# A change to a kernel

A Trainium2 kernel in Tile for eight cores. Each change is traced through the code before it is run; then its result is given, and at the end why.

## The inputs

From the reference program:

~~~python
kernel_name = 'mk_adaln_d2_jaxref_r8_d7e0b1'
~~~

The reference program's inputs, by name, type and shape, before any split over the cores:

~~~text
L0_attn_x: bfloat16 [1, 2048, 128]
L0_attn_W_q: bfloat16 [128, 128]
L0_attn_W_dkv: bfloat16 [128, 32]
L0_attn_W_uk: bfloat16 [32, 128]
L0_attn_W_uv: bfloat16 [32, 128]
L0_attn_W_o: bfloat16 [128, 128]
L0_attn_ln_gamma: bfloat16 [32]
L0_attn_ln_beta: bfloat16 [32]
L0_ffn_Wr: bfloat16 [8, 128]
L0_ffn_W1: bfloat16 [8, 128, 512]
L0_ffn_W2: bfloat16 [8, 512, 128]
L0_c: bfloat16 [1, 128]
L0_wmod: bfloat16 [128, 768]
L1_attn_Wq: bfloat16 [16, 8, 8]
L1_attn_Wk: bfloat16 [16, 8, 8]
L1_attn_Wv: bfloat16 [16, 8, 8]
L1_attn_Wo: bfloat16 [128, 128]
L1_ffn_gate_w: bfloat16 [8, 128]
L1_ffn_expert_gate: bfloat16 [8, 352, 128]
L1_ffn_expert_up: bfloat16 [8, 352, 128]
L1_ffn_expert_down: bfloat16 [8, 128, 352]
L1_ffn_shared_gate: bfloat16 [352, 128]
L1_ffn_shared_up: bfloat16 [352, 128]
L1_ffn_shared_down: bfloat16 [128, 352]
L1_c: bfloat16 [1, 128]
L1_wmod: bfloat16 [128, 768]
~~~

## The kernel

This version passes the check below. Parts that the changes do not touch are left out, as marked.

~~~python
import math
from contextlib import ExitStack
import numpy as np
import concourse.bass as bass
import concourse.tile as tile
from concourse import mybir
FP32 = mybir.dt.float32
FP16 = mybir.dt.float16
BF16 = mybir.dt.bfloat16
U32 = mybir.dt.uint32
AF = mybir.ActivationFunctionType
ALU = mybir.AluOpType
AX = mybir.AxisListType
T, D, H, HD, NC = 2048, 128, 16, 8, 8
Q = T // NC
# ... lines 16 to 23 stand in the diff
    rope = np.zeros((NC, 128, 2, Q), np.float32)
    amask = np.zeros((NC, 128, 128), np.float16)
    col = np.zeros((NC, 128, 24), np.float32)
    for c in range(NC):
        pos = (8 * np.arange(Q) + c).astype(np.float32)
        for p in range(128):
            d = p % 16
            if d < 8:
                ang = (pos * inv[d % 4]).astype(np.float32)
                rope[c, p, 0] = np.cos(ang) * s4
                rope[c, p, 1] = np.sin(ang) * s4 * (-1.0 if d < 4 else 1.0)
        for k in range(128):
# ... lines 36 to 39 left out
        for p in range(128):
            col[c, p, (p // 16) % 4] = 1.0
            col[c, p, 4] = 1.0 if p % 16 == 8 else 0.0
        for c2 in range(NC):
            col[c, :, 8 + c2] = 1.0 if c2 < c else 0.0
            col[c, :, 16 + c2] = 0.0
    bmask = np.zeros((128, 2, 32), np.float16)
# ... lines 47 to 52 left out
    bd = np.zeros((128, 16), np.float32)
    for p in range(128):
        bd[p, p // 8] = 1.0
    thr = np.tile(512.0 * np.arange(9, dtype=np.float32)[None], (128, 1))
    iota8 = np.tile(np.arange(8, dtype=np.float32)[None], (128, 1))
    tri = (np.arange(128)[:, None] < np.arange(128)[None, :]).astype(np.float32)
    misc = np.concatenate([bd, thr, iota8, tri, np.eye(128, dtype=np.float32)], axis=1)
    return rope, amask, col, bmask.reshape(128, 64), misc
def kernel(tc, ins, outs):
    nc = tc.nc
    rope_np, amask_np, col_np, bmask_np, misc_np = _tables()
    rope_d = nc.inline_tensor(rope_np, name="c_rope")
    amask_d = nc.inline_tensor(amask_np, name="c_amask")
    col_d = nc.inline_tensor(col_np, name="c_col")
    bmask_d = nc.inline_tensor(bmask_np, name="c_bmask")
    misc_d = nc.inline_tensor(misc_np, name="c_misc")
    id16_d = nc.inline_tensor(np.eye(128, dtype=np.float16), name="c_id16")
    V, S, G, PE = nc.vector, nc.scalar, nc.gpsimd, nc.tensor
    pid = nc.sync.partition_id()
    with ExitStack() as st:
        wp = st.enter_context(tc.tile_pool(name="w", bufs=1))
        sp = st.enter_context(tc.tile_pool(name="s", bufs=2))
        def wt(shape, dt, name):
            return wp.tile(shape, dt, name=name)
        x = wt([128, 2, D], BF16, "x_in")
        nc.sync.dma_start(
            out=x[:],
            in_=ins["L0_attn_x"][:, :, :].rearrange("o (t i c) d -> (o c) i t d", t=2, i=128, c=8)[bass.ds(pid, 1)].rearrange(
# ... lines 81 to 83 left out
        misc = wt([128, 16 + 9 + 8 + 128 + 128], FP32, "misc")
        nc.scalar.dma_start(out=misc[:], in_=misc_d[:, :])
        bd, thr, iota8 = misc[:, 0:16], misc[:, 16:25], misc[:, 25:33]
        tri, idf = misc[:, 33:161], misc[:, 161:289]
        cvec = wt([128, 2], BF16, "cvec")
        for l in range(2):
            nc.scalar.dma_start(out=cvec[:, l : l + 1], in_=ins[f"L{l}_c"][:, :].rearrange("o d -> d o"))
        wmod = [None, None]
        wmod[0] = wt([128, 768], BF16, "wmod0")
        nc.scalar.dma_start(out=wmod[0][:], in_=ins["L0_wmod"][:, :])
        wdkv = wt([128, 32], BF16, "wdkv")
        nc.sync.dma_start(out=wdkv[:], in_=ins["L0_attn_W_dkv"][:, :])
        wuk = wt([32, 128], BF16, "wuk")
        nc.sync.dma_start(out=wuk[:], in_=ins["L0_attn_W_uk"][:, :])
        wuv = wt([32, 128], BF16, "wuv")
        nc.sync.dma_start(out=wuv[:], in_=ins["L0_attn_W_uv"][:, :])
        lng = wt([32, 2], BF16, "lng")
        nc.sync.dma_start(out=lng[:, 0:1], in_=ins["L0_attn_ln_gamma"][:].rearrange("(p o) -> p o", o=1))
        nc.sync.dma_start(out=lng[:, 1:2], in_=ins["L0_attn_ln_beta"][:].rearrange("(p o) -> p o", o=1))
        wq = wt([128, 128], BF16, "wq")
        nc.sync.dma_start(out=wq[:], in_=ins["L0_attn_W_q"][:, :])
        col = wt([128, 24], FP32, "col")
        nc.sync.dma_start(out=col[:], in_=col_d[:, :, :][bass.ds(pid, 1)].rearrange("o p f -> (o p) f"))
        rope = wt([128, 2, Q], FP32, "rope")
        nc.sync.dma_start(out=rope[:], in_=rope_d[:, :, :, :][bass.ds(pid, 1)].rearrange("o p a f -> (o p) a f"))
        am = wt([128, 128], FP16, "am")
        nc.sync.dma_start(out=am[:], in_=amask_d[:, :, :][bass.ds(pid, 1)].rearrange("o p f -> (o p) f"))
        bm = wt([128, 2, 32], FP16, "bm")
        nc.sync.dma_start(out=bm[:], in_=bmask_d[:, :].rearrange("p (a b) -> p a b", a=2))
        id16 = wt([128, 128], FP16, "id16")
        nc.scalar.dma_start(out=id16[:], in_=id16_d[:, :])
        wo = [wt([128, 128], BF16, f"wo{l}") for l in range(2)]
        nc.sync.dma_start(out=wo[0][:], in_=ins["L0_attn_W_o"][:, :])
        nc.sync.dma_start(out=wo[1][:], in_=ins["L1_attn_Wo"][:, :])
        wmod[1] = wt([128, 768], BF16, "wmod1")
        nc.sync.dma_start(out=wmod[1][:], in_=ins["L1_wmod"][:, :])
        wqkv1 = wt([128, 3, 8], BF16, "wqkv1")
        for j, n in enumerate("qkv"):
            nc.sync.dma_start(out=wqkv1[:, j], in_=ins[f"L1_attn_W{n}"][:, :, :].rearrange("h d e -> (h d) e"))
        rt = [wt([8, 128], BF16, f"rt{l}") for l in range(2)]
        nc.sync.dma_start(out=rt[0][:], in_=ins["L0_ffn_Wr"][:, :])
        nc.sync.dma_start(out=rt[1][:], in_=ins["L1_ffn_gate_w"][:, :])
        w1 = wt([128, 8, 512], BF16, "w1")
        w2 = wt([128, 8, 4, 128], BF16, "w2")
        for hh in range(2):
            es = slice(4 * hh, 4 * hh + 4)
            nc.sync.dma_start(out=w1[:, es], in_=ins["L0_ffn_W1"][es].rearrange("e d f -> d e f"))
        for hh in range(4):
            es = slice(2 * hh, 2 * hh + 2)
# ... lines 133 to 155 stand in the diff
        G.memset(wka[:], 0.0)
        for dst, src in ((wka, wuk), (wqa, wq)):
            sv = src[:].rearrange("p (f h d) -> p f h d", f=2, h=8)
            for f in range(2):
# ... lines 160 to 175 stand in the diff
            S.activation(c32[:, 1:2], c32[:, 0:1], AF.Exp, scale=-1.0)
            V.tensor_scalar(c32[:, 2:3], c32[:, 1:2], 1.0, None, ALU.add)
            V.reciprocal(c32[:, 3:4], c32[:, 2:3])
            cs = sp.tile([128, 128], FP16, name="cs")
            V.tensor_scalar(cs[:], c32[:, 0:1].to_broadcast([128, 128]), c32[:, 3:4], None, ALU.mult)
            mc = wt([128, 4], FP32, f"mc{l}")
            gr = wt([128, 2, 128], FP32, f"gr{l}")
            ps = pool.tile([128, 512], FP32, name="ps_m", tag="misc")
            for j, k in enumerate((0, 1, 3, 4)):
                PE.matmul(ps[:, j : j + 1], wmod[l][:, 128 * k : 128 * k + 128], cs[:, 0:1], start=True, stop=True)
            for j, k in enumerate((2, 5)):
                PE.matmul(ps[:, 128 + 128 * j : 256 + 128 * j], cs[:], wmod[l][:, 128 * k : 128 * k + 128], start=True, stop=True)
            V.tensor_copy(mc[:], ps[:, 0:4])
            for j in (1, 3):
                V.tensor_scalar(mc[:, j : j + 1], mc[:, j : j + 1], 1.0, None, ALU.add)
            graw = sp.tile([128, 2, 128], FP32, name="graw")
            V.tensor_copy(graw[:], ps[:, 128:384].rearrange("p (a b) -> p a b", a=2))
            sg = sp.tile([128, 2, 128], FP32, name="sgn")
            V.tensor_scalar(sg[:], graw[:], 0.0, 2.0, ALU.is_ge, ALU.mult)
            ng = sp.tile([128, 2, 128], FP32, name="nabs")
            V.tensor_scalar(ng[:], graw[:], -1.0, None, ALU.mult)
            V.tensor_tensor(ng[:], ng[:], graw[:], ALU.max)
            V.tensor_scalar(ng[:], ng[:], 0.25, None, ALU.max)
            V.scalar_tensor_tensor(gr[:], sg[:], -1.0, ng[:], ALU.add, ALU.mult)
            woa = wt([128, 128], FP16, f"woa{l}")
            V.tensor_tensor(woa[:], wo[l][:], gr[:, 0], ALU.mult)
            return mc, gr, woa
        def norm(src, name):
            n, f = src.shape[1], src.shape[2]
            bs = sp.tile([128, 2, 6], FP32, name="bs")
            mv = sp.tile([128, 2, 2], FP32, name="mv")
            for t in range(n):
# ... lines 208 to 216 stand in the diff
            return xn
        def ht(xn, mc, j, pool, want32=False):
            ps = pool.tile([128, 512], FP32, name="ps_t", tag="misc")
            for t in range(2):
                PE.transpose(ps[:, 128 * t : 128 * t + 128], xn[:, t], idf)
            h = sp.tile([128, Q], FP16, name="hT")
            S.activation(h[:], ps[:, 0:Q], AF.Identity, bias=mc[:, j : j + 1], scale=mc[:, j + 1 : j + 2])
            h32 = None
            if want32:
                h32 = sp.tile([128, Q], FP32, name="hT32")
                V.tensor_scalar(h32[:], ps[:, 0:Q], mc[:, j + 1 : j + 2], mc[:, j : j + 1], ALU.mult, ALU.add)
            return h, h32
        kv = wt([128, 3, 8, Q], FP16, "kv")
# ... lines 230 to 234 left out
        def gather(kmine, vmine):
            with tc.collective(replica_groups=GROUPS, shared_outs=[kv[:]], sems=2) as cc:
                s0, s1 = cc.sems
                cc.remote_dma_broadcast_einops(kv[:, 0:2], kmine[:], remote_sem=s0, repeat="R p h f -> S p h R f")
                cc.remote_dma_broadcast_einops(kv[:, 2], vmine[:], remote_sem=s1, repeat="R p f -> S p R f")
                cc.wait_inc(s0, 16, acquire=[kv[:, 0:2]])
                cc.wait_inc(s1, 16, acquire=[kv[:, 2]])
        def attention(qm, woa, xres, xname):
            with tc.tile_pool(name="ps_s", bufs=3, space=bass.MemoryType.PSUM) as pss, tc.tile_pool(
                name="ps_a", bufs=1, space=bass.MemoryType.PSUM
            ) as psa:
                acc = psa.tile([128, 2, 16, 9], FP32, name="acc")
                for bq in range(2):
                    tp = pss.tile([128, 2, 512], FP32, name="S")[:].rearrange("p a b -> p (a b)").bitcast(FP16)
                    for bb in range(8):
                        b = 8 * bq + bb
                        PE.transpose(tp[:, 128 * bb : 128 * bb + 128], kvf[:, 2, bass.ds(b, 128, 16)], id16[:])
                    src = tp[:, 0:1024].rearrange("p (b h d) -> p b h d", b=8, h=16)
                    S.activation(vv[:, 8 * bq : 8 * bq + 8, :, 0:8], src, AF.Copy)
                groups = [(f, i) for f in range(2) for i in range(4)]
                qe = {}
                def fill(f, i, p, q_ap):
                    ps = pss.tile([128, 2, 512], FP32, name="S")
                    w0 = Q - 32 * p
                    for e in range(2):
                        for g in range(2):
                            rows = slice(64 * g, 64 * g + 64)
                            b = 2 * p + e
                            PE.matmul(
                                ps[:, g, e * w0 : e * w0 + w0],
                                kvf[rows, f, bass.ds(b, 128, 16)],
                                q_ap[rows, 32 * p : Q],
                                start=(e == 0),
                                stop=False,
                                skip_group_check=True,
                            )
                    for g in range(2):
                        rows = slice(64 * g, 64 * g + 64)
                        PE.matmul(
                            ps[:, g, 0 : 2 * w0].rearrange("p (e w) -> p e w", e=2)[:, :, 0:32],
                            am[rows, :],
                            bm[rows],
                            start=False,
                            stop=True,
                            skip_group_check=True,
# ... lines 280 to 300 stand in the diff
                            PE.transpose(tp[:, t, g], mm[:, g, 128 * t : 128 * t + 128], id16[:])
# ... lines 302 to 307 stand in the diff
                    qe[n] = sp.tile([128, Q], FP16, name="qe")
                    V.tensor_tensor(qe[n][:].rearrange("p (t q) -> p t q", t=2), tq[:, 0], qm[:, f, i].rearrange("p (t q) -> p t q", t=2), ALU.add)
                def estep(n, p):
# ... lines 311 to 317 stand in the diff
                    pt = pts[n % 2]
                    for e in range(2):
                        b = 2 * p + e
                        for g in range(2):
                            h = 8 * f + 4 * g + i
                            for t in range(2):
                                if t == 0 and b >= 8:
                                    continue
                                PE.matmul(
                                    acc[:, t, h],
# ... lines 328 to 349 stand in the diff
                for t in range(2):
                    V.tensor_tensor(o[:, t], acc[:, t, :, 0:8], li[:, t].unsqueeze(2).to_broadcast([128, 16, 8]), ALU.mult)
                tp = psa.tile([128, 2, 2, 128], FP16, name="tp")
                for t in range(2):
                    PE.transpose(tp[:, 0, t], o[:, t].rearrange("p h d -> p (h d)"), id16[:])
                ot = sp.tile([128, 2, 128], FP16, name="ot")
                V.tensor_copy(ot[:], tp[:, 0])
                ps = pss.tile([128, 2, 512], FP32, name="S")
                for t in range(2):
                    PE.matmul(ps[:, 0, 128 * t : 128 * t + 128], ot[:, t], woa[:], start=True, stop=True)
                xo = wt([128, 2, D], FP32, xname)
                V.tensor_tensor(xo[:], ps[:, 0, 0:Q].rearrange("p (t d) -> p t d", t=2), xres[:], ALU.add)
                return xo
        def mask_q(qr, qm):
            for i in range(4):
                V.tensor_scalar(qm[:, :, i], qr[:], col[:, i : i + 1], None, ALU.mult)
        def top2(lg, name):
# ... lines 367 to 373 left out
            oh = sp.tile([128, 2, 2, 8], FP32, name=name)
            for k in range(2):
                for t in range(2):
                    V.tensor_scalar(oh[:, k, t], iota8, ixf[:, t, k : k + 1], None, ALU.is_equal)
            return oh, mx
        def router_w(l, pool):
            r16 = sp.tile([8, 128], FP32, name="r32")
            V.tensor_copy(r16[:], rt[l][:])
            ps = pool.tile([128, 512], FP32, name="ps_r", tag="misc")
            PE.transpose(ps[:, 0:8], r16[:], idf[0:8, 0:8])
            rT = wt([128, 8], FP32, f"rT{l}")
            V.tensor_copy(rT[:], ps[:, 0:8])
            return rT
        with tc.tile_pool(name="ps0", bufs=2, space=bass.MemoryType.PSUM) as p0:
# ... lines 388 to 390 left out
            pl = p0.tile([128, 512], FP32, name="pl", tag="misc")
            for t in range(2):
                PE.matmul(pl[:, 32 * t : 32 * t + 32], h[:, 128 * t : 128 * t + 128], wdkv[:], start=True, stop=True)
# ... lines 394 to 396 left out
            plt = p0.tile([128, 512], FP32, name="plt", tag="misc")
            for t in range(2):
                PE.transpose(plt[0:32, 128 * t : 128 * t + 128], latn[:, t], idf)
            lng32 = sp.tile([32, 2], FP32, name="lng32")
            V.tensor_copy(lng32[:], lng[:])
            latT = sp.tile([32, Q], FP16, name="latT")
            V.tensor_scalar(latT[:], plt[0:32, 0:Q], lng32[:, 0:1], lng32[:, 1:2], ALU.mult, ALU.add)
            def rope_proj(wa, src, out, addc):
                t1 = sp.tile([128, 2, Q], FP32, name="rp1")
                t2 = sp.tile([128, 2, Q], FP32, name="rp2")
                for a, tt in ((0, t1), (1, t2)):
                    pk = p0.tile([128, 512], FP32, name="pk", tag="misc")
                    for f in range(2):
                        PE.matmul(
                            pk[:, Q * f : Q * f + Q], wa[:, a, f].rearrange("p h d -> p (h d)"), src[:], start=True, stop=True
                        )
                    V.tensor_tensor(
                        tt[:],
                        pk[:].rearrange("p (f q) -> p f q", f=2),
                        rope[:, a].unsqueeze(1).to_broadcast([128, 2, Q]),
                        ALU.mult,
                    )
                if addc is None:
                    V.tensor_tensor(out[:], t1[:], t2[:], ALU.add)
                else:
                    for f in range(2):
                        V.scalar_tensor_tensor(perm(out[:, f]), unp(t1[:, f]), addc, unp(t2[:, f]), ALU.add, ALU.add)
            kmine = wt([128, 2, Q], FP16, "kmine")
            rope_proj(wka, latT, kmine, col[:, 4:5])
            pv = p0.tile([128, 512], FP32, name="pv", tag="misc")
            PE.matmul(pv[:, 0:Q], wuv[:], latT[:], start=True, stop=True)
            vmine = wt([128, Q], FP16, "vmine")
            S.activation(perm(vmine[:]), unp(pv[:, 0:Q]), AF.Copy)
            gather(kmine, vmine)
            qr = sp.tile([128, 2, Q], FP16, name="qr")
            rope_proj(wqa, h, qr, None)
            qm = wt([128, 2, 4, Q], FP16, "qm")
            mask_q(qr, qm)
            mc1, gr1, woa1 = silu_cols(1, p0)
            rT0 = router_w(0, p0)
            rT1 = router_w(1, p0)
        wbd = wt([128, 3, 2, 8, 16], BF16, "wbd")
        G.memset(wbd[:], 0.0)
        for j in range(3):
            for f in range(2):
                G.tensor_tensor(
                    wbd[:, j, f, :, 0:8],
                    wqkv1[:, j].unsqueeze(1).to_broadcast([128, 8, 8]),
# ... lines 445 to 450 stand in the diff
        gT = {}
        with tc.tile_pool(name="ps1", bufs=1, space=bass.MemoryType.PSUM) as p1:
            xn = norm(x1[:], "xn")
            h, h32 = ht(xn, mc0, 2, p1, want32=True)
            lgp = p1.tile([128, 512], FP32, name="lgp", tag="misc")
            for t in range(2):
                PE.matmul(lgp[:, 8 * t : 8 * t + 8], h32[:, 128 * t : 128 * t + 128], rT0[:], start=True, stop=True)
            lg = sp.tile([128, 2, 8], FP32, name="lg")
            V.tensor_copy(lg[:], lgp[:, 0:16].rearrange("p (t e) -> p t e", t=2))
            oh, mx = top2(lg, "oh0")
            ohs = sp.tile([128, 2, 8], FP32, name="ohs")
            V.tensor_tensor(ohs[:], oh[:, 0], oh[:, 1], ALU.add)
            oha = wt([128, 8, 2, 8], FP32, "oha")
            with tc.collective(replica_groups=GROUPS, shared_outs=[oha[:]], sems=1) as cc:
                cc.remote_dma_broadcast_einops(
                    oha[:].rearrange("p r t e -> p r (t e)"),
                    ohs[:].rearrange("p t e -> p (t e)"),
                    remote_sem=cc.sems[0],
                    repeat="R p f -> S p R f",
                )
                cc.wait_inc(cc.sems[0], 16, acquire=[oha[:]])
            wgt = sp.tile([128, 2, 2], FP32, name="wgt")
            dv = sp.tile([128, 2], FP32, name="dv")
            V.tensor_tensor(dv[:], mx[:, :, 1], mx[:, :, 0], ALU.subtract)
            S.activation(dv[:], dv[:], AF.Exp)
            ds1 = sp.tile([128, 2], FP32, name="ds1")
            V.tensor_scalar(ds1[:], dv[:], 1.0, None, ALU.add)
# ... lines 478 to 491 stand in the diff
                            yp[:, t, e],
                            act[:, c, 128 * t : 128 * t + 128],
                            w2[:, e, c],
                            start=(c == 0),
# ... lines 496 to 547 stand in the diff
        with tc.tile_pool(name="ps2", bufs=2, space=bass.MemoryType.PSUM) as p2:
            xn = norm(x2[:], "xn")
            h, _ = ht(xn, mc1, 0, p2)
            pk = p2.tile([128, 512], FP32, name="pk1", tag="misc")
            for f in range(2):
                PE.matmul(pk[:, Q * f : Q * f + Q], wbd[:, 1, f].rearrange("p h d -> p (h d)"), h[:], start=True, stop=True)
            for f in range(2):
                S.activation(perm(kmine[:, f]), unp(pk[:, Q * f : Q * f + Q]), AF.Identity, bias=col[:, 4:5])
            pv = p2.tile([128, 512], FP32, name="pv1", tag="misc")
            PE.matmul(pv[:, 0:Q], wvb[:].rearrange("p h d -> p (h d)"), h[:], start=True, stop=True)
            V.tensor_copy(perm(vmine[:]), unp(pv[:, 0:Q]))
            gather(kmine, vmine)
            pq = p2.tile([128, 512], FP32, name="pq1", tag="misc")
            for f in range(2):
                PE.matmul(pq[:, Q * f : Q * f + Q], wbd[:, 0, f].rearrange("p h d -> p (h d)"), h[:], start=True, stop=True)
# ... lines 563 to 587 stand in the diff
            h, h32 = ht(xn, mc1, 2, p3, want32=True)
            lgp = p3.tile([128, 512], FP32, name="lgp", tag="misc")
            for t in range(2):
                PE.matmul(lgp[:, 8 * t : 8 * t + 8], h32[:, 128 * t : 128 * t + 128], rT1[:], start=True, stop=True)
            lg = sp.tile([128, 2, 8], FP32, name="lg")
            V.tensor_copy(lg[:], lgp[:, 0:16].rearrange("p (t e) -> p t e", t=2))
            nmx = sp.tile([128, 2], FP32, name="nmx")
            V.tensor_reduce(nmx[:], lg[:], AX.X, ALU.max, negate=True)
            ex = sp.tile([128, 2, 8], FP32, name="ex")
            sm = sp.tile([128, 2], FP32, name="sm")
            for t in range(2):
                S.activation(ex[:, t], lg[:, t], AF.Exp, bias=nmx[:, t : t + 1])
            V.tensor_reduce(sm[:], ex[:], AX.X, ALU.add)
            V.reciprocal(sm[:], sm[:])
            for t in range(2):
                V.tensor_scalar(ex[:, t], ex[:, t], sm[:, t : t + 1], None, ALU.mult)
            oh, mx = top2(ex, "oh1")
            tw = sp.tile([128, 2], FP32, name="tw")
            V.scalar_tensor_tensor(tw[:], mx[:, :, 0], 1e-20, mx[:, :, 1], ALU.add, ALU.add)
            V.reciprocal(tw[:], tw[:])
            cw = sp.tile([128, 2, 9], FP32, name="cw1")
            G.memset(cw[:], 1.0)
            V.tensor_tensor(oh[:, 0], oh[:, 0], oh[:, 1], ALU.add)
            V.tensor_tensor(oh[:, 0], oh[:, 0], ex[:], ALU.mult)
# ... lines 612 to 638 stand in the diff
                        V.tensor_copy(ny[:], yp[:, t])
# ... lines 640 to 645 stand in the diff
                V.tensor_tensor(fin[:, t], yacc[t][:], x3[:, t], ALU.add)
            fall = wt([128, 2, 8, D], BF16, "fall")
            with tc.collective(replica_groups=GROUPS, shared_outs=[fall[:]], sems=1) as cc:
                cc.remote_dma_broadcast_einops(fall[:], fin[:], remote_sem=cc.sems[0], repeat="R p t f -> S p t R f")
                cc.wait_inc(cc.sems[0], 16, acquire=[fall[:]])
# ... lines 651 to 663 stand in the diff
~~~

## The check

Each version is built for the chip and then run in the instruction-level simulator with its race detector on. The run must end, and the outputs must be finite and agree with the reference within bounds. A version can fail by a data race, a semaphore race, a deadlock, NaN or inf, wrong values, a read of memory that it has not written, or a refusal by the build. The simulator fills memory that was never written with NaN and refuses most reads of bytes that still belong to an earlier tile. Tile gives a tile its slot at its first write; tiles of one tag take their slots in the order in which the code first writes them, while other ready work may be reordered; a deadlock over slots is found when the kernel is built. The race detector takes semaphore waits and drains, with what follows from them, as order. Queue order serves between TensorE's matmuls and transposes, except in the row-tile case below; on another engine it does not order a compute instruction's write after an earlier compute instruction's read, whatever the distance. It also counts as data races, when nothing orders them, two engines on one PSUM bank and 32-partition quadrant, reads included; two matmuls from different row tiles of one tiling mode into one bank and quadrant; and two Pool instructions in which different Q7 cores both read or both write the same 16 partitions, the cores being counted from each operand's start partition. A wait on an engine's compute instruction covers its earlier compute instructions. Most reads of SBUF or PSUM bytes last written under another tensor's name are refused, padding included.

## Change 1, to the kernel above

~~~diff
--- before.py
+++ after.py
@@ -16,8 +16,9 @@
 EPS = 1e-5
 GROUPS = [list(range(8))]
 BIG = -30000.0
+ALL = ("core_a", "core_b", "hbm")
 def input_shard_spec():
-    return {}
+    return {f"L1_ffn_expert_{n}": (ALL, None, None) for n in ("gate", "up", "down")}
 def _tables():
     inv = (1.0 / 10000.0 ** (np.arange(4, dtype=np.float32) / np.float32(4))).astype(np.float32)
     s4 = 8.0 ** -0.25
@@ -133,23 +134,15 @@
             nc.sync.dma_start(out=w2[:, es], in_=ins["L0_ffn_W2"][es].rearrange("e (c p) d -> p e c d", p=128))
         raw = {}
         for n in ("gate", "up"):
-            ra = wt([128, 9, 2, 128], BF16, f"raw_{n}a")
-            rb = wt([96, 9, 128], BF16, f"raw_{n}b")
-            we, wsd = ins[f"L1_ffn_expert_{n}"], ins[f"L1_ffn_shared_{n}"]
-            nc.sync.dma_start(out=ra[:, 0], in_=wsd[0:256, :].rearrange("(c p) d -> p c d", p=128))
-            nc.sync.dma_start(out=rb[:, 0], in_=wsd[256:352, :])
-            for hh in range(4):
-                es = slice(2 * hh, 2 * hh + 2)
-                for cc in range(2):
-                    nc.sync.dma_start(
-                        out=ra[:, 1 + 2 * hh : 3 + 2 * hh, cc],
-                        in_=we[es, 128 * cc : 128 * cc + 128].rearrange("e p d -> p e d"),
-                    )
-            nc.sync.dma_start(out=rb[:, 1:9], in_=we[:, 256:352].rearrange("e p d -> p e d"))
+            ra = wt([128, 2, 2, 128], BF16, f"raw_{n}a")
+            rb = wt([96, 2, 128], BF16, f"raw_{n}b")
+            for j, src in enumerate((ins[f"L1_ffn_shared_{n}"][:, :], ins[f"L1_ffn_expert_{n}"][0])):
+                nc.sync.dma_start(out=ra[:, j], in_=src[0:256, :].rearrange("(c p) d -> p c d", p=128))
+                nc.sync.dma_start(out=rb[:, j], in_=src[256:352, :])
             raw[n] = (ra, rb)
-        rdn = wt([128, 9, 352], BF16, "raw_down")
+        rdn = wt([128, 2, 352], BF16, "raw_down")
         nc.sync.dma_start(out=rdn[:, 0], in_=ins["L1_ffn_shared_down"][:, :])
-        nc.sync.dma_start(out=rdn[:, 1:9], in_=ins["L1_ffn_expert_down"][:, :, :].rearrange("e d f -> d e f"))
+        nc.sync.dma_start(out=rdn[:, 1], in_=ins["L1_ffn_expert_down"][0])
         wqa = wt([128, 2, 2, 8, 16], BF16, "wqa")
         wka = wt([32, 2, 2, 8, 16], BF16, "wka")
         G.memset(wqa[:], 0.0)
@@ -160,16 +153,24 @@
                 G.tensor_copy(dst[:, 0, f, :, 0:8], sv[:, f])
                 G.tensor_copy(dst[:, 1, f, :, 0:4], sv[:, f, :, 4:8])
                 G.tensor_copy(dst[:, 1, f, :, 4:8], sv[:, f, :, 0:4])
+        idb_t = wt([128, 128], BF16, "idb")
+        V.tensor_copy(idb_t[:], idf)
+        idb = idb_t[:]
+        nhalf = wt([128, 2], FP32, "nhalf")
+        G.memset(nhalf[:], -0.5)
         m16 = [wt([128, 2, 128], FP16, f"m16_{i}") for i in range(4)]
         for i in range(4):
             G.memset(m16[i][:], 0.0)
         ones32 = wt([128, 128], FP32, "ones32")
         G.memset(ones32[:], 1.0)
         vv = wt([128, 16, 16, 9], BF16, "vv")
-        G.memset(vv[:], 1.0)
+        G.memset(vv[:, :, :, 8:9], 1.0)
         pts = [wt([128, 16, 2, Q], BF16, f"pt{i}") for i in range(2)]
         for i in range(2):
-            G.memset(pts[i][:], 0.0)
+            for p in range(8):
+                lo = 128 * (p // 4)
+                if 32 * p > lo:
+                    G.memset(pts[i][:, 2 * p : 2 * p + 2, :, lo : 32 * p], 0.0)
         def silu_cols(l, pool):
             c32 = sp.tile([128, 4], FP32, name="c32")
             V.tensor_copy(c32[:, 0:1], cvec[:, l : l + 1])
@@ -208,9 +209,8 @@
                 V.bn_stats(bs[:, t], src[:, t])
                 V.bn_aggr(mv[:, t], bs[:, t])
             rs = sp.tile([128, 2], FP32, name="rs")
-            V.tensor_scalar(rs[:], mv[:, :, 1], EPS, None, ALU.add)
-            S.activation(rs[:], rs[:], AF.Ln)
-            S.activation(rs[:], rs[:], AF.Exp, scale=-0.5)
+            G.tensor_scalar(rs[:], mv[:, :, 1], EPS, None, ALU.add)
+            G.tensor_tensor(rs[:], rs[:], nhalf[:], ALU.pow)
             xn = sp.tile([128, n, f], FP32, name=name)
             for t in range(n):
                 V.tensor_scalar(xn[:, t], src[:, t], mv[:, t, 0:1], rs[:, t : t + 1], ALU.subtract, ALU.mult)
@@ -280,21 +280,26 @@
                         )
                     return ps[:, :, 0 : 2 * w0].rearrange("p g (e w) -> p g e w", e=2), w0
                 mxa = {}
-                def mstep(n, p):
+                def mstep(n, p, via_act):
                     f, i = groups[n]
+                    ps, w0 = fill(f, i, p, qm[:, f, i])
                     if p == 0:
                         mxa[n] = sp.tile([128, 2, 2, Q], FP16, name="mx")
-                    ps, w0 = fill(f, i, p, qm[:, f, i])
+                        S.activation(mxa[n][:], ps, AF.Copy)
+                        return
                     a = mxa[n][:, :, :, 32 * p : Q]
-                    if p == 0:
-                        S.activation(a, ps, AF.Copy)
-                    else:
-                        for g in range(2):
-                            V.tensor_tensor(a[:, g], ps[:, g], a[:, g], ALU.max)
-                def mfin(n):
+                    if via_act:
+                        cp = sp.tile([128, 2, 2, Q], FP16, name="mcp")
+                        S.activation(cp[:, :, :, 32 * p : Q], ps, AF.Copy)
+                        ps = cp[:, :, :, 32 * p : Q]
+                    V.tensor_tensor(a, ps, a, ALU.max)
+                mfs = {}
+                def mf_a(n):
+                    mfs[n] = mm = sp.tile([128, 2, Q], FP16, name="mm")
+                    V.tensor_tensor(mm[:], mxa[n][:, :, 0], mxa[n][:, :, 1], ALU.max)
+                def mf_b(n):
                     f, i = groups[n]
-                    mm = sp.tile([128, 2, Q], FP16, name="mm")
-                    V.tensor_tensor(mm[:], mxa[n][:, :, 0], mxa[n][:, :, 1], ALU.max)
+                    mm = mfs[n]
                     tp = psa.tile([128, 2, 2, 128], FP16, name="tp")
                     for g in range(2):
                         for t in range(2):
@@ -302,6 +307,8 @@
                     V.tensor_reduce(
                         m16[i][:].rearrange("p t (g c) -> p t g c", g=2)[:, :, :, 16 * i + 8], tp[:], AX.X, ALU.max, negate=True
                     )
+                def mf_d(n):
+                    f, i = groups[n]
                     tq = psa.tile([128, 2, 2, 128], FP16, name="tp")
                     for t in range(2):
                         PE.transpose(tq[:, 0, t], m16[i][:, t], id16[:])
@@ -311,7 +318,7 @@
                     f, i = groups[n]
                     pt = pts[n % 2]
                     ps, w0 = fill(f, i, p, qe[n])
-                    for g in range(1):
+                    if True:
                         S.activation(pt[:, 2 * p : 2 * p + 2, :, 32 * p : Q].rearrange("p e g q -> p g e q"), ps, AF.Exp)
                 def pvstep(n, p):
                     f, i = groups[n]
@@ -328,22 +335,27 @@
                                     pt[:, b, g, 128 * t : 128 * t + 128],
                                     vv[:, b, h],
                                     start=(n == 0 and b == 0 and g == 0 and t == 0),
-                                    stop=(b == 7 + 8 * t),
+                                    stop=True,
                                     skip_group_check=True,
                                 )
-                for p in range(8):
-                    mstep(0, p)
-                mfin(0)
-                for n in range(8):
-                    for p in range(8):
-                        if n < 7:
-                            mstep(n + 1, p)
-                        estep(n, p)
-                        if p > 0:
-                            pvstep(n, p - 1)
-                    if n < 7:
-                        mfin(n + 1)
-                    pvstep(n, 7)
+                order = (0, 7, 1, 6, 2, 5, 3, 4)
+                lag = 7
+                for mq in range(32 + lag + 1):
+                    eq = mq - lag
+                    for k in range(2):
+                        if mq < 32:
+                            mstep(mq // 4, order[2 * (mq % 4) + k], mq < lag and k == 0)
+                        if 0 <= eq < 32:
+                            estep(eq // 4, order[2 * (eq % 4) + k])
+                    if 0 <= eq - 1 < 32:
+                        for k in range(2):
+                            pvstep((eq - 1) // 4, order[2 * ((eq - 1) % 4) + k])
+                    if mq < 32 and mq % 4 == 3:
+                        mf_a(mq // 4)
+                    if mq % 4 == 0 and 0 < mq <= 32:
+                        mf_b(mq // 4 - 1)
+                    if mq % 4 == 1 and 1 < mq <= 33:
+                        mf_d(mq // 4 - 1)
                 li = sp.tile([128, 2, 16], FP32, name="li")
                 V.reciprocal(li[:], acc[:, :, :, 8])
                 o = sp.tile([128, 2, 16, 8], FP16, name="o")
@@ -445,6 +457,30 @@
                     bd[:, 8 * f : 8 * f + 8].unsqueeze(2).to_broadcast([128, 8, 8]),
                     ALU.mult,
                 )
+        wsh = wt([128, 3, 384], BF16, "wsh")
+        wmy = wt([128, 3, 384], BF16, "wmy")
+        wex = wt([128, 8, 3, 384], BF16, "wex")
+        for dst in (wsh, wmy):
+            G.memset(dst[:, 0:2, 352:384], 0.0)
+            G.memset(dst[:, 2, 256:384], 0.0)
+        with tc.tile_pool(name="psw", bufs=2, space=bass.MemoryType.PSUM) as pw:
+            for j, dst in ((1, wmy), (0, wsh)):
+                for k, n in enumerate(("gate", "up")):
+                    ra, rb = raw[n]
+                    ps = pw.tile([128, 1024], BF16, name="wtp")
+                    for c in range(2):
+                        PE.transpose(ps[:, 128 * c : 128 * c + 128], ra[:, j, c], idb)
+                    PE.transpose(ps[:, 256:352], rb[:, j], idb[0:96, 0:96])
+                    S.activation(dst[:, k, 0:352], ps[:, 0:352], AF.Copy)
+                ps = pw.tile([128, 1024], BF16, name="wtp")
+                for c in range(3):
+                    w = 128 if c < 2 else 96
+                    PE.transpose(ps[0:w, 128 * c : 128 * c + 128], rdn[:, j, 128 * c : 128 * c + w], idb)
+                V.tensor_copy(dst[:, 2, 0:256], ps[:, 0:256])
+                V.tensor_copy(dst[0:96, 2, 256:384], ps[0:96, 256:384])
+        with tc.collective(replica_groups=GROUPS, shared_outs=[wex[:]], sems=1) as cc:
+            cc.remote_dma_broadcast_einops(wex[:], wmy[:], remote_sem=cc.sems[0], repeat="R p k f -> S p R k f")
+            cc.wait_inc(cc.sems[0], 16, acquire=[wex[:]])
         wvb = wt([128, 16, 8], BF16, "wvb")
         G.tensor_copy(wvb[:], wbd[:, 2, :, :, 0:8].rearrange("p f h d -> p (f h) d"))
         x1 = attention(qm, woa0, x, "x1")
@@ -478,14 +514,7 @@
             V.reciprocal(wgt[:, :, 0], ds1[:])
             V.tensor_tensor(wgt[:, :, 1], wgt[:, :, 0], dv[:], ALU.mult)
             yp = p1.tile([128, 2, 8, 128], FP32, name="yp")
-            for e in range(8):
-                act = sp.tile([128, 4, Q], BF16, name="act0")
-                for cpair in range(2):
-                    hp = p1.tile([128, 2, Q], FP32, name="hp", bufs=2)
-                    for c2 in range(2):
-                        c = 2 * cpair + c2
-                        PE.matmul(hp[:, c2], w1[:, e, 128 * c : 128 * c + 128], h[:], start=True, stop=True)
-                    S.activation(act[:, 2 * cpair : 2 * cpair + 2], hp[:], AF.Gelu)
+            def l0_down(e, act):
                 for t in range(2):
                     for c in range(4):
                         PE.matmul(
@@ -496,52 +525,71 @@
                             stop=(c == 3),
                             skip_group_check=True,
                         )
-            tot = sp.tile([128, 2, 8], FP32, name="tot")
-            V.tensor_reduce(tot[:], oha[:].rearrange("p r t e -> p t e r"), AX.X, ALU.add)
-            les = sp.tile([128, 8, 2, 8], FP32, name="les")
-            V.tensor_tensor(
-                les[:].rearrange("p r t e -> p r (t e)"),
-                oha[:].rearrange("p r t e -> p r (t e)"),
-                col[:, 8:16].unsqueeze(2).to_broadcast([128, 8, 16]),
-                ALU.mult,
-            )
-            lsum = sp.tile([128, 2, 8], FP32, name="lsum")
-            V.tensor_reduce(lsum[:], les[:].rearrange("p r t e -> p t e r"), AX.X, ALU.add)
-            rk = p1.tile([128, 512], FP32, name="rk", tag="misc")
-            PE.matmul(rk[:, 0:16], tri, tot[:].rearrange("p t e -> p (t e)"), start=True, stop=True)
-            PE.matmul(rk[:, 32:48], ones32[:], tot[:].rearrange("p t e -> p (t e)"), start=True, stop=True)
-            cn = sp.tile([128, 2, 8], FP32, name="cn")
-            V.tensor_copy(cn[:], rk[:, 32:48].rearrange("p (t e) -> p t e", t=2))
-            off = sp.tile([128, 2, 8], FP32, name="off")
-            ca = sp.tile([128, 8], FP32, name="call")
-            V.tensor_tensor(ca[:], cn[:, 0], cn[:, 1], ALU.add)
-            sc = sp.tile([128, 8], FP32, name="scn")
-            V.tensor_tensor_scan(sc[:], ca[:], ca[:], 0.0, ALU.add, ALU.bypass)
-            V.tensor_tensor(off[:, 0], sc[:], ca[:], ALU.subtract)
-            V.tensor_tensor(off[:, 1], off[:, 0], cn[:, 0], ALU.add)
-            rp = sp.tile([128, 2, 8], FP32, name="rp")
-            V.tensor_tensor(rp[:], rk[:, 0:16].rearrange("p (t e) -> p t e", t=2), lsum[:], ALU.add)
-            V.tensor_tensor(rp[:], rp[:], off[:], ALU.add)
-            cw = sp.tile([128, 2, 8], FP32, name="cw")
-            for k in range(2):
-                pm = sp.tile([128, 2, 8], FP32, name="pm")
-                V.tensor_tensor(pm[:], rp[:], oh[:, k], ALU.mult)
-                ps_ = sp.tile([128, 2], FP32, name="pos")
-                V.tensor_reduce(ps_[:], pm[:], AX.X, ALU.add)
-                for t in range(2):
-                    ge = sp.tile([128, 9], FP32, name="ge")
-                    V.tensor_scalar(ge[:], thr, ps_[:, t : t + 1], wgt[:, t, k : k + 1], ALU.is_le, ALU.mult)
-                    if k == 0:
-                        V.tensor_tensor(cw[:, t], ge[:, 0:8], ge[:, 1:9], ALU.subtract)
+            def positions():
+                tot = sp.tile([128, 2, 8], FP32, name="tot")
+                V.tensor_reduce(tot[:], oha[:].rearrange("p r t e -> p t e r"), AX.X, ALU.add)
+                les = sp.tile([128, 8, 2, 8], FP32, name="les")
+                V.tensor_tensor(
+                    les[:].rearrange("p r t e -> p r (t e)"),
+                    oha[:].rearrange("p r t e -> p r (t e)"),
+                    col[:, 8:16].unsqueeze(2).to_broadcast([128, 8, 16]),
+                    ALU.mult,
+                )
+                lsum = sp.tile([128, 2, 8], FP32, name="lsum")
+                V.tensor_reduce(lsum[:], les[:].rearrange("p r t e -> p t e r"), AX.X, ALU.add)
+                rk = p1.tile([128, 512], FP32, name="rk", tag="misc")
+                PE.matmul(rk[:, 0:16], tri, tot[:].rearrange("p t e -> p (t e)"), start=True, stop=True)
+                PE.matmul(rk[:, 32:48], ones32[:], tot[:].rearrange("p t e -> p (t e)"), start=True, stop=True)
+                cn = sp.tile([128, 2, 8], FP32, name="cn")
+                V.tensor_copy(cn[:], rk[:, 32:48].rearrange("p (t e) -> p t e", t=2))
+                off = sp.tile([128, 2, 8], FP32, name="off")
+                ca = sp.tile([128, 8], FP32, name="call")
+                V.tensor_tensor(ca[:], cn[:, 0], cn[:, 1], ALU.add)
+                sc = sp.tile([128, 8], FP32, name="scn")
+                V.tensor_tensor_scan(sc[:], ca[:], ca[:], 0.0, ALU.add, ALU.bypass)
+                V.tensor_tensor(off[:, 0], sc[:], ca[:], ALU.subtract)
+                V.tensor_tensor(off[:, 1], off[:, 0], cn[:, 0], ALU.add)
+                rp = sp.tile([128, 2, 8], FP32, name="rp")
+                V.tensor_tensor(rp[:], rk[:, 0:16].rearrange("p (t e) -> p t e", t=2), lsum[:], ALU.add)
+                V.tensor_tensor(rp[:], rp[:], off[:], ALU.add)
+                cw = sp.tile([128, 2, 8], FP32, name="cw")
+                for k in range(2):
+                    pm = sp.tile([128, 2, 8], FP32, name="pm")
+                    V.tensor_tensor(pm[:], rp[:], oh[:, k], ALU.mult)
+                    ps_ = sp.tile([128, 2], FP32, name="pos")
+                    V.tensor_reduce(ps_[:], pm[:], AX.X, ALU.add)
+                    for t in range(2):
+                        ge = sp.tile([128, 9], FP32, name="ge")
+                        V.tensor_scalar(ge[:], thr, ps_[:, t : t + 1], wgt[:, t, k : k + 1], ALU.is_le, ALU.mult)
+                        if k == 0:
+                            V.tensor_tensor(cw[:, t], ge[:, 0:8], ge[:, 1:9], ALU.subtract)
+                        else:
+                            dd = sp.tile([128, 8], FP32, name="dd")
+                            V.tensor_tensor(dd[:], ge[:, 0:8], ge[:, 1:9], ALU.subtract)
+                            V.tensor_tensor(cw[:, t], cw[:, t], dd[:], ALU.add)
+                return cw
+            prev = None
+            for e in range(8):
+                act = sp.tile([128, 4, Q], BF16, name="act0")
+                for cpair in range(2):
+                    hp = p1.tile([128, 2, Q], FP32, name="hp", bufs=3)
+                    for c2 in range(2):
+                        c = 2 * cpair + c2
+                        PE.matmul(hp[:, c2], w1[:, e, 128 * c : 128 * c + 128], h[:], start=True, stop=True)
+                    S.activation(act[:, 2 * cpair : 2 * cpair + 2], hp[:], AF.Gelu)
+                if prev is not None:
+                    l0_down(e - 1, prev)
+                prev = act
+                if e == 5:
+                    cw = positions()
+            l0_down(7, prev)
+            y = sp.tile([128, 2, 128], FP32, name="y")
+            for e in range(8):
+                for t in range(2):
+                    if e == 0:
+                        V.tensor_scalar(y[:, t], yp[:, t, e], cw[:, t, e : e + 1], None, ALU.mult)
                     else:
-                        dd = sp.tile([128, 8], FP32, name="dd")
-                        V.tensor_tensor(dd[:], ge[:, 0:8], ge[:, 1:9], ALU.subtract)
-                        V.tensor_tensor(cw[:, t], cw[:, t], dd[:], ALU.add)
-            ys = sp.tile([128, 2, 8, 128], FP32, name="ys", bufs=1)
-            y = sp.tile([128, 2, 128], FP32, name="y")
-            for t in range(2):
-                V.tensor_tensor(ys[:, t], yp[:, t], cw[:, t].unsqueeze(2).to_broadcast([128, 8, 128]), ALU.mult)
-                V.tensor_reduce(y[:, t], ys[:, t].rearrange("p e d -> p d e"), AX.X, ALU.add)
+                        V.scalar_tensor_tensor(y[:, t], yp[:, t, e], cw[:, t, e : e + 1], y[:, t], ALU.mult, ALU.add)
             V.tensor_tensor(y[:], y[:], gr0[:, 1].unsqueeze(1).to_broadcast([128, 2, 128]), ALU.mult)
             x2 = wt([128, 2, D], FP32, "x2")
             V.tensor_tensor(x2[:], x1[:], y[:], ALU.add)
@@ -563,25 +611,6 @@
             qr = sp.tile([128, 2, Q], FP16, name="qr")
             S.activation(qr[:], pq[:].rearrange("p (f q) -> p f q", f=2), AF.Copy, scale=8.0**-0.5)
             mask_q(qr, qm)
-            gtT = {}
-            for n in ("gate", "up"):
-                dst = wt([128, 9, 352], BF16, f"T_{n}")
-                ra, rb = raw[n]
-                for e in range(9):
-                    ps = p2.tile([128, 1024], BF16, name="wtp", bufs=2)
-                    for c in range(2):
-                        PE.transpose(ps[:, 128 * c : 128 * c + 128], ra[:, e, c], idb(nc, tc, wp))
-                    PE.transpose(ps[:, 256:352], rb[:, e], idb(nc, tc, wp)[0:96, 0:96])
-                    S.activation(dst[:, e], ps[:, 0:352], AF.Copy)
-                gtT[n] = dst
-            dT = wt([128, 9, 3, 128], BF16, "T_down")
-            for e in range(9):
-                ps = p2.tile([128, 1024], BF16, name="wtp", bufs=2)
-                for c in range(3):
-                    w = 128 if c < 2 else 96
-                    PE.transpose(ps[0:w, 128 * c : 128 * c + 128], rdn[:, e, 128 * c : 128 * c + w], idb(nc, tc, wp))
-                S.activation(dT[:, e, 0:2], ps[:, 0:256].rearrange("p (c d) -> p c d", c=2), AF.Copy)
-                S.activation(dT[0:96, e, 2], ps[0:96, 256:384], AF.Copy)
         x3 = attention(qm, woa1, x2, "x3")
         with tc.tile_pool(name="ps3", bufs=1, space=bass.MemoryType.PSUM) as p3:
             xn = norm(x3[:], "xn")
@@ -612,27 +641,12 @@
             for t in range(2):
                 V.tensor_scalar(cw[:, t, 1:9], oh[:, 0, t], tw[:, t : t + 1], None, ALU.mult)
             yacc = [None, None]
-            order = list(range(9))
-            for e in order:
-                act = sp.tile([128, 3, Q], BF16, name="act1")
-                sg = sp.tile([128, 3, Q], BF16, name="sg1")
-                gp = p3.tile([128, 2, 512], FP32, name="gp", bufs=1)
-                up = p3.tile([128, 2, 512], FP32, name="up", bufs=1)
-                for c in range(3):
-                    w = 128 if c < 2 else 96
-                    PE.matmul(gp[0:w, c // 2, Q * (c % 2) : Q * (c % 2) + Q], gtT["gate"][:, e, 128 * c : 128 * c + w], h[:], start=True, stop=True)
-                for c in range(3):
-                    w = 128 if c < 2 else 96
-                    PE.matmul(up[0:w, c // 2, Q * (c % 2) : Q * (c % 2) + Q], gtT["up"][:, e, 128 * c : 128 * c + w], h[:], start=True, stop=True)
-                S.activation(sg[:, 0:2], gp[:, 0].rearrange("p (c q) -> p c q", c=2), AF.Silu)
-                S.activation(sg[0:96, 2], gp[0:96, 1, 0:Q], AF.Silu)
-                V.tensor_tensor(act[:, 0:2], up[:, 0].rearrange("p (c q) -> p c q", c=2), sg[:, 0:2], ALU.mult)
-                V.tensor_tensor(act[0:96, 2], up[0:96, 1, 0:Q], sg[0:96, 2], ALU.mult)
-                yp = p3.tile([128, 2, 128], FP32, name="yp1", bufs=2)
+            def l1_down(e, act):
+                w = wsh[:] if e == 0 else wex[:, e - 1]
+                yp = p3.tile([128, 2, 128], FP32, name="yp1")
                 for t in range(2):
                     for c in range(3):
-                        w = 128 if c < 2 else 96
-                        PE.matmul(yp[:, t], act[0:w, c, 128 * t : 128 * t + 128], dT[0:w, e, c], start=(c == 0), stop=(c == 2), skip_group_check=True)
+                        PE.matmul(yp[:, t], act[:, c, 128 * t : 128 * t + 128], w[:, 2, 128 * c : 128 * c + 128], start=(c == 0), stop=(c == 2), skip_group_check=True)
                 for t in range(2):
                     ny = sp.tile([128, 128], FP32, name=f"ya{t}")
                     if yacc[t] is None:
@@ -640,6 +654,22 @@
                     else:
                         V.scalar_tensor_tensor(ny[:], yp[:, t], cw[:, t, e : e + 1], yacc[t][:], ALU.mult, ALU.add)
                     yacc[t] = ny
+            prev = None
+            for e in range(9):
+                w = wsh[:] if e == 0 else wex[:, e - 1]
+                act = sp.tile([128, 3, Q], BF16, name="act1")
+                sg = sp.tile([128, 3, Q], BF16, name="sg1")
+                gp = p3.tile([128, 3, Q], FP32, name="gp", bufs=1)
+                up = p3.tile([128, 3, Q], FP32, name="up", bufs=2)
+                for k, dst in ((0, gp), (1, up)):
+                    for c in range(3):
+                        PE.matmul(dst[:, c], w[:, k, 128 * c : 128 * c + 128], h[:], start=True, stop=True, skip_group_check=True)
+                S.activation(sg[:], gp[:], AF.Silu)
+                V.tensor_tensor(act[:], up[:], sg[:], ALU.mult)
+                if prev is not None:
+                    l1_down(e - 1, prev)
+                prev = act
+            l1_down(8, prev)
             fin = wt([128, 2, D], BF16, "fin")
             for t in range(2):
                 V.tensor_tensor(yacc[t][:], yacc[t][:], gr1[:, 1], ALU.mult)
@@ -651,13 +681,3 @@
             nc.sync.dma_start(
                 out=outs[0][:, :, :].rearrange("o (t i r) d -> i (o t) r d", t=2, i=128, r=8), in_=fall[:]
             )
-_IDB = {}
-def idb(nc, tc, wp):
-    if _IDB.get("nc") is not nc:
-        d = nc.inline_tensor(np.eye(128, dtype=np.float32), name="c_idb")
-        t32 = wp.tile([128, 128], FP32, name="idb32")
-        nc.sync.dma_start(out=t32[:], in_=d[:, :])
-        t = wp.tile([128, 128], BF16, name="idb")
-        nc.gpsimd.tensor_copy(t[:], t32[:])
-        _IDB["nc"], _IDB["t"] = nc, t
-    return _IDB["t"][:]
~~~

### Trace

1. The hunks, in order.
 - `input_shard_spec` now splits the three L1 expert weights on dim 0.
 - `ra`, `rb`, `rdn` shrink from nine entries to two: shared and own expert.
 - `idb` is cast on Vector; `nhalf` is new; the memsets of `vv` and `pts` shrink.
 - `norm` replaces Ln/Exp with a Pool add and a Pool `pow`.
 - Attention: `mstep` gains `via_act` and a tile `mcp`; `mfin` splits into `mf_a`, `mf_b`, `mf_d`; the p order and lag change; `stop=True` on every matmul of `pvstep`.
 - New `wsh`, `wmy`, `wex`, PSUM pool `psw`, and a collective with one semaphore.
 - L0 experts: `l0_down` delayed by one, `hp` bufs 3, `positions()` at e == 5, new `y` sum.
 - The old weight transposes go; the L1 loop is delayed by one with padded widths; the module-level `idb` goes.

2. Shards. The full expert tensor is indexed `[0]`, giving `[352, 128]` for gate and up and `[128, 352]` for down. `src[0:256, :]` becomes `[128, 2, 128]` for `ra[:, j]`, and `src[256:352, :]` is `[96, 128]` for `rb[:, j]`: shapes agree. Does core R hold expert R? `wex[:, e - 1]` needs it. The axis tuple ends in `"hbm"`, and the Trainium skill's architecture page pairs NC0+NC1, NC2+NC3 on one HBM stack, which suits a least significant axis. The mesh order itself is not printed, so this stays a residual risk, not a fault shown.

3. Narrowed memsets. Does anything now read unwritten bytes? In `vv`, column 8 is set for all 16 by 16 entries, and the two `bq` activations write columns 0:8 of b 0..7 and 8..15. In `pts`, p = 0 needs no zero, since exp writes 0:256. p = 3 zeroes 0:96 and exp writes 96:256. p = 4 has lo = 128 = 32p, no memset, exp writes 128:256. p = 7 zeroes 128:224 and exp writes 224:256. `pvstep` skips t = 0 for b >= 8, so columns 0:128 there are never read. Covered exactly.

4. `norm`. `rs` is `[128, 2]`, `nhalf` `[128, 2]`, `mv` is SBUF. Pool touches no PSUM here, and every operand starts at partition 0, so each Q7 core keeps its own partitions. `nhalf` is memset before the first call. Variance plus 1e-5 is positive, so the power is finite. The Trainium skill does not say which ALU operations Pool takes, leaving `pow` a small build risk.

5. `mstep`. p = 0 is first in `order`, so the Copy fills the whole `[128, 2, 2, 256]` tile before any max. For mq < 7 and k == 0, p is 0, 1, 2, 3; p = 0 returns, and the others write `cp[:, :, :, 32p:Q]` and read just that. The other path gives Vector one PSUM and one SBUF input, which the Trainium skill's PSUM page allows.

6. Attention schedule. mq runs 0..39. `mf_a(0)` at mq 3, `mf_b(0)` at 4, `mf_d(0)` at 5; `estep(0)` starts at mq 7, so `qe[0]` exists. Middle: n = 3 maxes at 12..15, `mf_d` at 17, `estep` at 19..22. Last: `mf_a(7)` at 31, `mf_b(7)` at 32, `mf_d(7)` at 33, `estep(7)` at 35..38, `pvstep` to 39. All 32 pairs run.
 Can `qe`, with two slots, be overtaken? `qe[n+2]` is written at 4n+13 and `qe[n]` is last read at 4n+10. `mx[n]` ends at 4n+3, before the next tile but one. `tp` is used by `mf_b`, drained by the reduce, and reused in `mf_d` one turn later. `m16[i]` returns only four groups on. No slot waits on later code.

7. Accumulation in `acc`. The single start is at n = 0, b = 0, g = 0, t = 0. p = 0 leads `order`, so it is truly the first matmul; later first touches find clear bits and overwrite. `acc` is 1152 B, alone in its bank. `stop=True` on each: the PSUM page states the last flag has no effect. Banks: S 3 × 2, `acc` 1, `tp` 1, total 8.

8. Weight preparation. `wtp` is 2048 B, one bank, two slots; `ps0` has closed. Transposes write columns 0:128, 128:256, 256:352, and ACT reads 0:352. For down, c = 2 writes 96 partitions and Vector reads `ps[0:96, 256:384]`. Memsets supply gate and up columns 352:384, and down partitions 96:128 of columns 256:384. So all 1152 elements of `wmy` and `wsh` are written before use. `idb` is bf16 like the data.

9. The collective. `wex` is `[128, 8, 3, 384]`, the source `[128, 3, 384]`, and `"R p k f -> S p R k f"` places R after p, as the shapes need. It has its own `cc.sems[0]`, waited to 16 with `acquire=[wex[:]]`. Could a peer's early write hit live bytes? `wex` comes from `wp`, bufs 1, under its own name, and nothing else writes it. `wmy` is never rewritten after sending. No second increment source appears.

10. L0. Banks: misc 1, `yp` 4, `hp` 3: 8. Trip e = 0 stores `prev`; e = 1 fills its act and then runs `l0_down(0)`; e = 2 reuses act slot 0 after that; `l0_down(7)` closes. Each `yp[:, t, e]` group runs c = 0..3 unbroken, so another start clearing the bank's bits leaves finished sums standing. Does `rk` at e == 5 hang PE? It waits on `tot`, hence on the `oha` collective, whose `ohs` needs only earlier PE work: no cycle. The `y` loop writes at e == 0 and adds afterwards, one PSUM input each.

11. L1. Banks: misc 1, `gp` 3072 B padded to 2, `up` 2 × 2, `yp1` 1: 8. c = 0, 1 lie in one bank and c = 2 starts the next, so no matmul crosses. With 128 columns, `gp[96:128, 2]` receives zeros instead of staying unwritten, Silu gives zero, and the down rows there are zero. `cw` in the closure is the nine-wide tile assigned before the loop. e = 0 takes `wsh`, e = 8 takes `wex[:, 7]`, and `l1_down(8)` ends it. `act1` alternates as in step 10.

12. Space. The raw and transposed nine-entry tiles and `ys` go; `wex` at 18432 B and two `mcp` at 2048 B come. The total falls.

13. Weighing. No unwritten read, uncovered slot or bank excess was found. The riskiest new access is the L1 read of `wex` with peers writing it; `cc.wait_inc(cc.sems[0], 16, acquire=[wex[:]])` closes it. What remains is the shard order and Pool `pow`. The forecast is a pass, with wrong values from shard order as the likeliest alternative.

Verdict before the run: it passes the check (chance of passing: 80 in 100).

### Result

The version passed the check.

## Why change 1 passed

A near version was refused by the build:

~~~text
AssertionError: tensor_scalar on nc.gpsimd: op0=add and op1=pow must each be one of bypass, add, subtract, mult, max, min, is_equal, is_gt, is_ge, is_le, is_lt, the Pool engine's TENSOR_SCALAR op set (neuron-cc: NCC_IXCG966 "Instruction engine check failed (Pool)"; a bit-vector op pair is a Vector-engine-only form there, NCC_IBIR766). not_equal and the bit-vector ops run on nc.vector.tensor_scalar; divide, pow, mod and abs_max on neither engine's tensor_scalar
~~~

From that version to this one:

~~~diff
--- before.py
+++ after.py
@@ -157,4 +157,6 @@
         V.tensor_copy(idb_t[:], idf)
         idb = idb_t[:]
+        nhalf = wt([128, 2], FP32, "nhalf")
+        G.memset(nhalf[:], -0.5)
         m16 = [wt([128, 2, 128], FP16, f"m16_{i}") for i in range(4)]
         for i in range(4):
@@ -208,5 +210,6 @@
                 V.bn_aggr(mv[:, t], bs[:, t])
             rs = sp.tile([128, 2], FP32, name="rs")
-            G.tensor_scalar(rs[:], mv[:, :, 1], EPS, -0.5, ALU.add, ALU.pow)
+            G.tensor_scalar(rs[:], mv[:, :, 1], EPS, None, ALU.add)
+            G.tensor_tensor(rs[:], rs[:], nhalf[:], ALU.pow)
             xn = sp.tile([128, n, f], FP32, name=name)
             for t in range(n):
~~~

The easiest place to break was `norm`, where Ln and Exp give way to a power on Pool. The near version wrote `G.tensor_scalar(rs[:], mv[:, :, 1], EPS, -0.5, ALU.add, ALU.pow)`, and the build refused it: its message says both ops of a Pool `tensor_scalar` must come from a short list that lacks pow, and that pow runs on neither engine's `tensor_scalar`. This version keeps only the add there, `G.tensor_scalar(rs[:], mv[:, :, 1], EPS, None, ALU.add)`, and raises to the power with `G.tensor_tensor(rs[:], rs[:], nhalf[:], ALU.pow)`. The exponent is a tile, filled by `G.memset(nhalf[:], -0.5)` before any call. The message rules on `tensor_scalar` only; that the `tensor_tensor` form is accepted and gives right values is shown by the pass.

The gathered weights also hold. Each core adds 2 to every receiver's semaphore, 16 in all, which is the count in `cc.wait_inc(cc.sems[0], 16, acquire=[wex[:]])`; later reads of `wex` wait for it. The memsets on `wmy` and `wsh` fill what the transposes leave out, so the padded matmuls in L1 read written bytes. In attention, `order` begins with 0, so the one `start=True` stays the first matmul into `acc`.

On a chip. No chip run of this version is shown, and a pass in the simulator leaves that open.

The trace in hindsight. The forecast was right. Steps 3, 7, 8 and 9 decided it on the printed lines. Step 4 found the deciding place but left `pow` open as "a small build risk" without separating `tensor_tensor` from `tensor_scalar`; the result and the message settle that doubt. Step 2 rested on a guess about which expert each core holds; the agreeing outputs settle it in the simulator. Its words "The full expert tensor is indexed `[0]`" are wrong: with the weights split on dim 0, `[0]` takes the one expert of the core's own shard; on a full tensor every core would send expert 0.

Step 12 is right about `wex` and the two `mcp`, but its list of arrivals is incomplete: it omits `wsh` and `wmy` at 2304 B each, besides the small `nhalf`. The total still falls: `T_gate` and `T_up` at 6336 B each, `T_down` at 6912 B and `ys` at 8192 B go, and the raw tiles shrink from 20160 B to 4480 B. Bank counts in steps 7, 10 and 11 recount to 8.

To carry over. When arithmetic moves to Pool, check each op against the set allowed for that instruction form: an op refused in `tensor_scalar` may be accepted as `tensor_tensor` with a written exponent tile.
